# A change to a kernel

A Trainium2 kernel in Tile for eight cores. Each change is traced through the code before it is run; then its result is given, and at the end why.

## The inputs

From the reference program:

~~~python
kernel_name = 'mk_conv_preact_d4_conv_nchw16_r4_77368a'
~~~

The reference program's inputs, by name, type and shape, before any split over the cores:

~~~text
x: bfloat16 [8, 16, 128, 128]
L0_conv_w_experts: bfloat16 [3, 16, 16, 3, 3]
L0_conv_bias: bfloat16 [16]
L0_conv_fc_w: bfloat16 [3, 16]
L0_conv_fc_b: bfloat16 [3]
L1_conv_weight: bfloat16 [16, 1, 3, 3]
L3_conv_w1: bfloat16 [64, 128]
L3_conv_w2: bfloat16 [64, 64]
L3_conv_w3: bfloat16 [64, 64]
L3_conv_w4: bfloat16 [64, 64]
L3_conv_w5: bfloat16 [64, 64]
~~~

## The kernel

This version passes the check below.

~~~python
from contextlib import ExitStack
import numpy as np
import concourse.bass as bass
from concourse import mybir
from concourse.libnrt import PhysicalAddress, get_dma_mask_from_physical, logical_to_physical_core_id
from concourse.mybir import AluOpType as A, ActivationFunctionType as F
BF = mybir.dt.bfloat16
F32 = mybir.dt.float32
WP = 132
def input_shard_spec():
    return {"x": (("core_a", "core_b", "hbm"), None, None, None)}
def _bf16(a):
    return np.ascontiguousarray(a.astype(mybir.dt.np(BF)))
def _consts():
    p = np.arange(128)
    j, c = p // 16, p % 16
    same_c = (c[:, None] == c[None, :]).astype(np.float32)
    gm = ((c[:, None] // 2) == (c[None, :] // 2)).astype(np.float32) / 16.0
    dj = j[:, None] - j[None, :]
    ident = np.eye(128, dtype=np.float32)
    pz = np.arange(96)
    tz, cz, gz = pz // 48, (pz % 48) // 3, pz % 3
    ph = np.zeros((128, 96), np.float32)
    ph[cz, pz] = 1.0
    mk = np.zeros((128, 3, 8), np.float32)
    for dy in range(3):
        for jp in range(8):
            mk[:, dy, jp] = (j == jp + dy - 1)
    dc = (c[:, None] == np.arange(16)[None, :]).astype(np.float32)
    mh = np.zeros((128, 128), np.float32)
    mh[pz, np.where(tz == 1, 7, 0) * 16 + cz] = 1.0
    sel = np.zeros((128, 16), np.float32)
    row = np.arange(64)
    sel[row, (row // 32) * 8 + row % 8] = 1.0
    gs = (p[:, None] // 8 == np.arange(16)[None, :]).astype(np.float32)
    biga = np.concatenate([ident, gm, ph, same_c], 1)
    big = np.concatenate([mh, same_c * (dj >= 0), same_c * (dj <= 0), mk.reshape(128, 24), dc, sel, gs], 1)
    rd = np.zeros((16, 8, 128), np.float32)
    rb = np.zeros((16, 8, 128), np.float32)
    rh = np.zeros((16, 6, 96), np.float32)
    for d in range(8):
        rd[c, d, p] = (j == d)
        rb[c, d, p] = np.abs(j - d) <= 1
    for t in range(2):
        for g in range(3):
            rh[cz, 3 * t + g, pz] = (tz == t) & (gz == g)
    small = np.concatenate([rd.reshape(16, -1), rh.reshape(16, -1), rb.reshape(16, -1)], 1)
    h = np.arange(128)
    cnt1 = np.minimum(h + 8, 127) - np.maximum(h - 8, 0) + 1
    hh = 8 * np.arange(16)[None, :] + j[:, None]
    cnt = cnt1[hh][:, :, None] * cnt1[None, None, :] / 289.0 - 1.0
    return dict(biga=_bf16(biga), big=_bf16(big), small=_bf16(small), cnt=_bf16(cnt.reshape(128, 2048)))
def _flat(t):
    return t.rearrange("p a b -> p (a b)")
def _shift3(ap, off, n):
    f = _flat(ap)
    return bass.AP(f.tensor, f.offset + off, [list(f.ap[0]), [1, 3], [1, n]])
def kernel(tc, ins, outs):
    nc = tc.nc
    POOLQ = (3,)
    order = (
        "P00 N10 N20 P10 V00A M00D1 P50 V10D E001 P40 V500 V501 M10D1 M50D1 E101 P30 V40D E501 P51 V300 V301 "
        "M40D1 P01 M30D1 E401 V51D P11 E301 P41 V01D V11A P60 M51D1 M01G1 V411 V410 E511 M11D1 P20 M41D1 V60D "
        "E411 P42 E111 V20D M60G1 P52 E011 V420 P70 M20D1 V421 V52D E201 P31 V70D E601 M52G1 P21 V31A P12 "
        "M42D1 M70D1 V21D P02 E701 P61 M31G1 V12A V02D E422 M21D1 M02D2 V61D P53 E212 P43 V53D M61G1 P32 V43D "
        "E022 P22 V32D P03 M53G1 E611 P13 M43D1 M32D1 V22A P71 V03D E321 P62 V13D M03G1 P33 E432 V71D F20 "
        "V33A M13D1 M22D1 M71G1 O20 E221 V62D P23 E032 V23D M62G1 F00 E711 M33D1 M23D1 P72 O00 E232 V72D F10 "
        "E621 M72D1 P63 O10 E721 P73 V630 V631 V73A M63D1 E631 M73D1 F30 E731 F40 O30 O40 "
    )
    cdata = _consts()
    K = {k: nc.inline_tensor(v, name="k_" + k) for k, v in cdata.items()}
    out = outs[0]
    xi = ins["x"][0]
    V, S, T, G, Q = nc.vector, nc.scalar, nc.tensor, nc.gpsimd, nc.sync
    with (
        tc.sbuf_pool(name="cst", bufs=1) as cp,
        tc.sbuf_pool(name="act", bufs=1) as ap,
        tc.sbuf_pool(name="sm", bufs=1) as sp,
        tc.sbuf_pool(name="mlp", bufs=3) as mp,
        tc.manual_schedule(),
        ExitStack() as late,
        ExitStack() as front,
    ):
        def cst(name, shape, dt=BF):
            return cp.tile(shape, dt, name="c_" + name)
        def small(name, n=1, dt=F32):
            return sp.tile([128, n], dt, name=name)
        XR = ap.tile([128, 16, 128], BF, name="XR")
        X0 = ap.tile([128, 16, WP], BF, name="X0")
        ZS = ap.tile([32, 16, WP], BF, name="ZS")
        ZX = ap.tile([96, 16, WP], BF, name="ZX")
        E0 = cst("e0", [16, 3, 16, 9])
        CA = cst("ca", [128, cdata["biga"].shape[1]])
        C16 = cst("c16", [16, cdata["small"].shape[1]])
        CB = cst("cb", [128, cdata["big"].shape[1]])
        SW = cst("sw", [16, 13])
        fcb = cst("fcb", [128, 3])
        w1n = cst("w1n", [64, 128])
        WN = [cst(f"wn{l}", [64, 2, 64]) for l in (2, 3, 4)]
        w5n = cst("w5n", [64, 2, 64])
        CNT = cst("cnt", [128, 16, 128])
        Q.dma_start(out=XR[:], in_=xi.rearrange("c (r j) w -> j c r w", j=8))
        w_e = ins["L0_conv_w_experts"]
        Q.dma_start(out=E0[:], in_=w_e[:, :, :, :, :].rearrange("n o c a b -> c n o (a b)"))
        Q.dma_start(out=C16[:], in_=K["small"][:, :])
        Q.dma_start(out=CA[:], in_=K["biga"][:, :])
        warm = small("warm", 2)
        V.memset(warm[:], 0.0)
        S.activation(warm[:, 0:1], warm[:, 1:2], F.Exp)
        xr = xi.rearrange("c (r j) w -> c r j w", j=8)
        S.dma_start(out=ZS[0:16, 1:16, 2:130], in_=xr[:, 0:15, 7, :])
        S.dma_start(out=ZS[16:32, 0:15, 2:130], in_=xr[:, 1:16, 0, :])
        S.dma_start(out=ZS[0:16, 0:1, 2:130], in_=xi[:, 1:2, :])
        S.dma_start(out=ZS[16:32, 15:16, 2:130], in_=xi[:, 126:127, :])
        Q.dma_start(out=CB[:], in_=K["big"][:, :])
        G.dma_start(out=SW[:, 0:3], in_=ins["L0_conv_fc_w"][:, :].rearrange("n c -> c n"))
        G.dma_start(out=SW[:, 3:4], in_=ins["L0_conv_bias"][:, None])
        G.dma_start(out=SW[:, 4:13], in_=ins["L1_conv_weight"][:, :, :, :].rearrange("c one a b -> c (one a b)"))
        G.dma_start(out=fcb[:], in_=ins["L0_conv_fc_b"][None, :].broadcast_to([128, 3]))
        G.dma_start(out=w1n[:], in_=ins["L3_conv_w1"][:, :])
        for wn, l in zip(WN, (2, 3, 4)):
            G.dma_start(out=wn[:], in_=ins[f"L3_conv_w{l}"][:, :].unsqueeze(1).broadcast_to([64, 2, 64]))
        G.dma_start(out=w5n[:], in_=ins["L3_conv_w5"][:, :].unsqueeze(1).broadcast_to([64, 2, 64]))
        G.dma_start(out=CNT[:], in_=K["cnt"][:, :].rearrange("p (r w) -> p r w", r=16))
        def cut(t, pos, n):
            pos[0] += n
            return t[:, pos[0] - n:pos[0]]
        pa_, pb_ = [0], [0]
        ID, gmb, phb, SC = cut(CA, pa_, 128), cut(CA, pa_, 128), cut(CA, pa_, 96), cut(CA, pa_, 128)
        MHL, VP, VN = cut(CB, pb_, 128), cut(CB, pb_, 128), cut(CB, pb_, 128)
        MK = cut(CB, pb_, 24).rearrange("p (a b) -> p a b", a=3)
        DC, SEL, GS = cut(CB, pb_, 16), cut(CB, pb_, 16), cut(CB, pb_, 16)
        VB = (VP, SC, VN)
        RD = C16[:, 0:1024].rearrange("c (d p) -> c d p", d=8)
        RH = C16[:, 1024:1600].rearrange("c (d p) -> c d p", d=6)
        RB = C16[:, 1600:2624].rearrange("c (d p) -> c d p", d=8)
        HZ = cst("hz", [128, 640])
        V.memset(HZ[:], 0.0)
        mhalf = small("mhalf", 2)
        V.memset(mhalf[:, 0:1], -0.5)
        V.memset(mhalf[:, 1:2], 0.5)
        one = small("one")
        V.memset(one[:], 1.0)
        ones = cst("ones", [128, 128], F32)
        V.memset(ones[:], 1.0)
        onec = cst("onec", [128, 1])
        V.memset(onec[:], 1.0)
        EPS = small("EPS", 2)
        V.memset(EPS[:, 0:1], 0.0)
        V.memset(EPS[:, 1:2], 1e-5)
        Y = ap.tile([128, 16, WP], BF, name="Y")
        ZY = ap.tile([96, 16, WP], BF, name="ZY")
        X1 = ap.tile([128, 16, 128], BF, name="X1")
        X2 = ap.tile([128, 18, 144], BF, name="X2")
        X3 = ap.tile([128, 16, 128], BF, name="X3")
        H = ap.tile([128, 18, 128], BF, name="H")
        XN = ap.tile([128, 16, WP], BF, name="XN")
        H3 = ap.tile([128, 18, 128], BF, name="H3")
        WH0 = cst("wh0", [96, 8, 16])
        WF = cst("wf", [128, 2, 5, 128], F32)
        WS = cst("ws", [128, 2, 5, 128])
        W5 = cst("w5", [128, 2, 32])
        V.memset(ZS[:, :, 0:2], 0.0)
        V.memset(ZS[:, :, 130:132], 0.0)
        V.memset(WH0[:], 0.0)
        V.memset(Y[:, :, 0:2], 0.0)
        V.memset(Y[:, :, 130:132], 0.0)
        V.memset(ZY[:], 0.0)
        V.memset(X2[:, :, 0:8], 0.0)
        V.memset(X2[:, :, 136:144], 0.0)
        V.memset(X2[:, 0:18:17, 8:136], 0.0)
        for t in (H, H3):
            V.memset(t[:, 0:18:17, :], 0.0)
        V.memset(XN[:, :, 0:2], 0.0)
        V.memset(XN[:, :, 130:132], 0.0)
        V.memset(WF[:, :, 4, :], 0.0)
        V.memset(W5[:], 0.0)
        if True:
            pa = front.enter_context(tc.psum_pool(name="pa", bufs=1))
            pr = front.enter_context(tc.psum_pool(name="pr", bufs=6))
            SMP = pa.tile([128, 512], F32, name="SMP")
            SM, PW = SMP[:, 0:128], SMP[:, 128:512]
            DUM = pa.tile([128, 512], F32, name="DUM")
            def acc_tile():
                return pr.tile([128, 512], F32, name="acc")
            def heat(n, w=384):
                for _ in range(n):
                    T.matmul(DUM[:, 0:w], HZ[:, 0:128], HZ[:, 128:128 + w], start=True, stop=True)
            def rows(q):
                return slice(4 * q, 4 * q + 4)
            def stat_pre(bn, mm, bias=None):
                V.bn_aggr(mm[:], bn[:].rearrange("p a b -> p (a b)"))
                if bias is not None:
                    V.tensor_scalar(mm[:, 0:1], mm[:, 0:1], bias, None, A.add)
                V.scalar_tensor_tensor(mm[:, 1:2], mm[:, 0:1], mm[:, 0:1], mm[:, 1:2], A.mult, A.add)
            def variance(ve, ms):
                V.scalar_tensor_tensor(ve[:], ms[:, 0:1], ms[:, 0:1], ms[:, 1:2], A.mult, A.subtract, reverse1=True)
            def stat_post(ps, tag):
                ms, ve = small("ms" + tag, 2), small("ve" + tag)
                V.tensor_tensor(ms[:], ps, EPS[:], A.add)
                variance(ve, ms)
                return ms, ve
            def power(ve, tag, k=0):
                rs = small("rs" + tag)
                G.tensor_tensor(rs[:], ve[:], mhalf[:, k:k + 1], A.pow)
                return rs
            ME = cst("me", [128, 3, 3, 8, 16])
            MH = cst("mh", [96, 3, 2, 16])
            EV = E0[:].rearrange("c n o d -> c n d o")
            pj = [acc_tile() for b in range(4)]
            def expand(jp):
                dys = [dy for dy in range(3) if 0 <= jp + dy - 1 < 8]
                o_ap = pj[jp // 3][:, (jp % 3) * 144:(jp % 3) * 144 + 144]
                for i, dy in enumerate(dys):
                    T.matmul(o_ap, RD[:, jp + dy - 1, :], EV[:, :, dy * 3:dy * 3 + 3, :],
                             start=(i == 0), stop=(i == len(dys) - 1))
            def me_copy(b):
                n = min(3, 8 - 3 * b)
                S.copy(ME[:, :, :, 3 * b:3 * b + n, :].rearrange("p n d j o -> p (n d) j o"),
                       pj[b][:, :144 * n].rearrange("p (j m o) -> p m j o", j=n, o=16))
            def x0_copy(q):
                S.copy(X0[:, rows(q), 2:130], XR[:, rows(q), :])
            bn0 = sp.tile([128, 3, 6], F32, name="bn0")
            for q in range(3):
                V.bn_stats(bn0[:, q, :], _flat(XR[:, rows(q), :]))
            SA = small("SA", 2)
            junk = mp.tile([128, 512], BF, name="junk")
            S.activation(X0[:, rows(3), 2:130], XR[:, rows(3), :], F.Copy, accum_out=SA[:, 0:1])
            S.activation(junk[:], _flat(XR[:, rows(3), :]), F.Square, accum_out=SA[:, 1:2])
            GMF = cst("gmf", [128, 224], F32)
            S.copy(GMF[:], CA[:, 128:352])
            GM, PH = GMF[:, 0:128], GMF[0:16, 128:224]
            GK, GM75 = cst("gk", [128, 128], F32), cst("gm75", [128, 128], F32)
            S.mul(GK[:], CA[:, 128:256], 1.0 / 2048.0)
            S.mul(GM75[:], CA[:, 128:256], 0.75)
            heat(22)
            for jp in range(6):
                expand(jp)
            mm0, mt = small("mm0", 2), small("mt")
            stat_pre(bn0, mm0)
            T.matmul(SM[:, 0:2], GK[:], SA[:], start=True, stop=False)
            T.matmul(SM[:, 0:2], GM75[:], mm0[:], start=False, stop=True)
            T.matmul(pj[3][:, 96:109], SC[0:16, :], SW[:], start=True, stop=True)
            for jp in range(6, 8):
                expand(jp)
            fcs = small("fcs", 6)
            me_copy(0)
            me_copy(1)
            S.mul(fcs[:, 3:6], fcb[:], 1.0 / 128.0)
            S.mul(fcs[:, 0:3], pj[3][:, 96:99], 0.125)
            wrep = small("wrep", 13)
            S.copy(wrep[:], pj[3][:, 96:109])
            ac = [acc_tile() for q in range(4)]
            def id0(q):
                T.matmul(ac[q][:], ID, XR[:, rows(q), :], start=True, stop=False)
            id0(0)
            id0(1)
            for t in range(2):
                for g in range(3):
                    T.matmul(pj[3][0:96, 48 * t:48 * t + 48], RH[:, 3 * t + g, :], EV[:, :, 6 * t + g, :],
                             start=(g == 0), stop=(g == 2))
            T.matmul(pj[3][:, 128:192], w1n[:], CA[0:64, 0:64], start=True, stop=True)
            me_copy(2)
            G.tensor_copy(X0[:, :, 1:2], XR[:, :, 1:2])
            G.tensor_copy(X0[:, :, 130:131], XR[:, :, 126:127])
            G.tensor_copy(ZS[:, :, 1:2], ZS[:, :, 3:4])
            G.tensor_copy(ZS[:, :, 130:131], ZS[:, :, 128:129])
            Q.dma_start(out=_flat(ZX[:])[:, 1:2111], in_=_shift3(ZS[:], 0, 2110))
            V.tensor_scalar(mt[:], SA[:, 0:1], 1.0 / 2048.0, None, A.mult)
            V.scalar_tensor_tensor(mt[:], mm0[:, 0:1], 0.75, mt[:], A.mult, A.add)
            V.tensor_copy(X0[:, rows(0), 2:130], XR[:, rows(0), :])
            ms0, ve0 = stat_post(SM[:, 0:2], "0")
            S.copy(MH[:].rearrange("p n t o -> p t n o"), pj[3][0:96, 0:96].rearrange("p (t n o) -> p t n o", t=2, n=3))
            rs0 = power(ve0, "0")
            GR = [(0, 1), (2, 3), (4, 5), (6,), (7,)]
            box = [ap.tile([128, 4, 4 * len(g), 128], BF, name=f"box{i}") for i, g in enumerate(GR)]
            own = nc.partition_id(engines=[mybir.EngineType.Pool, mybir.EngineType.SP])
            cc = late.enter_context(tc.collective(replica_groups=[list(range(8))], shared_outs=[b[:] for b in box], sems=5))
            cc.wait_entry_barrier(synchronizes=[])
            pool_ = small("pool_")
            V.tensor_tensor(pool_[:], mt[:], ms0[:, 0:1], A.subtract)
            fp = small("fp", 3)
            V.tensor_scalar(fp[:], fcs[:, 0:3], pool_[:], None, A.mult)
            ex = small("ex", 4)
            V.tensor_copy(ex[:, 3:4], ms0[:, 0:1])
            mb = small("mb", 2, BF)
            V.tensor_copy(mb[:, 0:1], ms0[:, 0:1])
            w1T = cst("w1T", [128, 64])
            S.copy(w1T[:], pj[3][:, 128:192])
            b0 = wrep[:, 3:4]
            fr = small("fr", 3)
            V.scalar_tensor_tensor(fr[:], fp[:], rs0[:], fcs[:, 3:6], A.mult, A.add)
            V.tensor_copy(X0[:, rows(1), 2:130], XR[:, rows(1), :])
            lg = SM[:, 16:19]
            T.matmul(lg, ones[:], fr[:], start=True, stop=True)
            for t in range(2):
                for g in range(3):
                    T.matmul(DUM[0:96, 480:481], RH[:, 3 * t + g, :], SW[:, 4 + 6 * t + g:5 + 6 * t + g],
                             start=(t + g == 0), stop=(t + g == 3))
            T.matmul(DUM[0:16, 384:448], GS, w1T[:], start=True, stop=True)
            id0(2)
            id0(3)
            heat(3)
            nm = small("nm")
            V.tensor_reduce(nm[:], lg, mybir.AxisListType.X, A.max, negate=True)
            smx = small("smx")
            S.activation(ex[:, 0:3], lg, F.Exp, bias=nm[:], accum_out=smx[:])
            w1b = sp.tile([16, 64], BF, name="w1b")
            S.copy(w1b[:], DUM[0:16, 384:448])
            x0_copy(2)
            w1hf = small("w1hf")
            S.copy(w1hf[0:96, :], DUM[0:96, 480:481])
            V.reciprocal(smx[:], smx[:])
            V.tensor_scalar(ex[:, 0:3], ex[:, 0:3], smx[:], rs0[:], A.mult, A.mult)
            T.matmul(SM[0:96, 24:28], PH, ex[0:16, :], start=True, stop=True)
            W0 = cst("w0", [128, 3, 128])
            exh = sp.tile([96, 4], F32, name="exh")
            def mix(n, dst, src, e):
                if n == 0:
                    V.tensor_scalar(dst, src, e[:, 0:1], None, A.mult)
                else:
                    V.scalar_tensor_tensor(dst, src, e[:, n:n + 1], dst, A.mult, A.add)
            def mix_dx(n, a, b):
                mix(n, _flat(W0[:, a:b, :]), ME[:, n, a:b].rearrange("p d j o -> p (d j o)"), ex)
            mix_dx(0, 0, 1)
            mix_dx(0, 1, 3)
            mix_dx(1, 0, 1)
            mix_dx(2, 0, 1)
            V.tensor_copy(exh[:], SM[0:96, 24:28])
            mix_dx(1, 1, 3)
            mix(0, WH0[:, 0:8:7, :], MH[:, 0], exh)
            mix_dx(2, 1, 3)
            mix(1, WH0[:, 0:8:7, :], MH[:, 1], exh)
            V.tensor_copy(mb[0:96, 1:2], exh[:, 3:4])
            mix(2, WH0[:, 0:8:7, :], MH[:, 2], exh)
            WHf = _flat(WH0[:])
            bn1 = sp.tile([128, 4, 6], F32, name="bn1")
            bias0 = small("bias0")
            def main0(q, dx):
                for i in dx:
                    T.matmul(ac[q][:], W0[:, i, :], X0[:, rows(q), 1 + i:129 + i], start=False, stop=False)
            def halo0(q):
                T.matmul(ac[q][:], WHf, ZX[:, rows(q), 2:130], start=False, stop=True)
            for q in range(4):
                main0(q, (0,))
            main0(0, (1, 2))
            main0(1, (1, 2))
            halo0(0)
            halo0(1)
            for i in range(3):
                T.matmul(SM[:, 32:33], W0[:, i, :], mb[:, 0:1], start=(i == 0), stop=False)
            T.matmul(SM[:, 32:33], WHf, mb[0:96, 1:2], start=False, stop=True)
            for q in (2, 3):
                main0(q, (1, 2))
                halo0(q)
            V.bn_stats(bn1[:, 0, :], ac[0][:])
            V.bn_stats(bn1[:, 1, :], ac[1][:])
            V.scalar_tensor_tensor(bias0[:], SM[:, 32:33], -1.0, b0, A.mult, A.add)
            for q in (2, 3):
                V.bn_stats(bn1[:, q, :], ac[q][:])
            ORD = (0, 2, 1, 3, 4, 6, 5, 7)
            pA, pC = acc_tile(), acc_tile()
            for d in range(8):
                T.matmul(pA[:, 64 * d:64 * d + 64], RB[:, ORD[d], :], w1b[:], start=True, stop=True)
            for d in range(8):
                T.matmul(pC[:, 64 * d:64 * d + 64], RD[:, ORD[d], :], w1b[:], start=True, stop=True)
            for i in range(3):
                T.matmul(PW[:, 128 + 64 * i:192 + 64 * i], _flat(WN[i][:]), CA[0:64, 0:64], start=True, stop=True)
            T.matmul(PW[:, 320:336], _flat(w5n[:]), SEL[0:64, :], start=True, stop=True)
            for q in range(4):
                S.activation(_flat(X1[:, rows(q), :]), ac[q][:], F.Identity, bias=bias0[:])
            E1 = cst("e1", [128, 3, 8], F32)
            e1t = cst("e1t", [128, 3, 8], F32)
            w1s = wrep[:, 4:13].rearrange("p (a b) -> p a b", a=3)
            for dy in range(3):
                tgt = E1 if dy == 0 else e1t
                G.tensor_tensor(tgt[:], MK[:, dy].unsqueeze(1).broadcast_to([128, 3, 8]),
                                w1s[:, dy].unsqueeze(2).broadcast_to([128, 3, 8]), A.mult)
                if dy:
                    G.tensor_tensor(E1[:], E1[:], e1t[:], A.add)
            W1u = cst("w1u", [128, 24, 16])
            G.tensor_tensor(W1u[:], _flat(E1[:]).unsqueeze(2).broadcast_to([128, 24, 16]),
                            DC.unsqueeze(1).broadcast_to([128, 24, 16]), A.mult)
            ac = [acc_tile() for q in range(4)]
            def res1(q):
                T.matmul(ac[q][:], ID, X1[:, rows(q), :], start=True, stop=False)
            res1(0)
            res1(1)
            mm1 = small("mm1", 2)
            stat_pre(bn1, mm1, bias0[:])
            T.matmul(SM[:, 40:42], GM, mm1[:], start=True, stop=True)
            res1(2)
            res1(3)
            ms1, ve1 = stat_post(SM[:, 40:42], "1")
            rs1 = power(ve1, "1")
            heat(5)
            for q in (0, 1, 3):
                S.activation(Y[:, rows(q), 2:130], X1[:, rows(q), :], F.Abs, scale=-1.0, bias=ms1[:, 0:1])
            S.copy(WF[:, :, 0:4:2, :], pA[:].rearrange("p (u k f) -> p u k f", u=2, k=2))
            ta = mp.tile([128, 4, 128], BF, name="ta")
            V.tensor_scalar(ta[:], X1[:, rows(2), :], ms1[:, 0:1], None, A.subtract)
            W1 = cst("w1", [128, 3, 128])
            V.tensor_scalar(_flat(W1[:]), _flat(W1u[:]), rs1[:], None, A.mult)
            V.scalar_tensor_tensor(Y[:, rows(2), 2:130], ta[:], -1.0, ta[:], A.mult, A.max)
            ZYf = _flat(ZY[:])
            HN = 8 * WP
            Q.dma_start(out=ZYf[0:48, 133:133 + HN - WP - 2], in_=_shift3(Y[112:128], 0, HN - WP - 2))
            G.dma_start(out=ZYf[48:96, 1:1 + HN - 2], in_=_shift3(Y[0:16], WP, HN - 2))
            Q.dma_start(out=ZYf[0:48, HN + 1:2 * HN - 1], in_=_shift3(Y[112:128], HN - WP, HN - 2))
            G.dma_start(out=ZYf[48:96, HN + 1:2 * HN - WP - 1], in_=_shift3(Y[0:16], HN + WP, HN - WP - 2))
            T.matmul(SM[0:96, 48:49], PH, rs1[0:16, :], start=True, stop=True)
            rsh = sp.tile([96, 1], F32, name="rsh")
            V.tensor_copy(rsh[:], SM[0:96, 48:49])
            W1H = cst("w1hl", [96, 128])
            V.tensor_scalar(W1H[:], MHL[0:96, :], w1hf[0:96, :], rsh[:], A.mult, A.mult)
            def main1(q):
                for i in range(3):
                    T.matmul(ac[q][:], W1[:, i, :], Y[:, rows(q), 1 + i:129 + i], start=False, stop=False)
            def halo1(q):
                T.matmul(ac[q][:], W1H[:], ZY[:, rows(q), 2:130], start=False, stop=True)
            main1(0)
            main1(1)
            main1(2)
            halo1(0)
            halo1(1)
            main1(3)
            halo1(2)
            halo1(3)
            S.mul(WF[:, :, 1:4:2, :], pC[:].rearrange("p (u k f) -> p u k f", u=2, k=2), -1.0)
            S.copy(WF[:, 0, 4, 0:64], pC[:, 448:512])
            S.copy(WF[:, 1, 4, 64:128], pC[:, 0:64])
            WT = []
            for i in range(3):
                pt = PW[:, 128 + 64 * i:192 + 64 * i]
                wt = cst(f"wt{i}", [128, 2, 64])
                S.copy(wt[:, 0, :], pt)
                S.mul(wt[:, 1, :], pt, -1.0)
                WT.append(wt)
            p5 = PW[:, 320:336]
            for k in range(2):
                for sg in range(2):
                    S.mul(W5[64 * k:64 * k + 64, sg, 16 * k:16 * k + 16], p5[64 * k:64 * k + 64, :], (0.025, -0.025)[sg])
            SQ = small("SQ", 10)
            V.memset(SQ[:, 8:9], 0.0)
            V.memset(SQ[:, 9:10], 2048.0 * 1e-5)
            s2, s16 = {}, {}
            for q in range(4):
                s2[q] = cst(f"s2{q}", [128, 4, 144])
            def x2(q):
                return X2[:, 1 + 4 * q:5 + 4 * q, :]
            def add2(e, q):
                e.tensor_tensor(s2[q][:, :, 0:142], x2(q)[:, :, 0:142], x2(q)[:, :, 1:143], A.add)
            def evac2(q):
                S.activation(x2(q)[:, :, 8:136], ac[q][:].rearrange("p (a b) -> p a b", a=4), F.Identity,
                             accum_out=SQ[:, 2 * q:2 * q + 1])
            def square(q):
                S.activation(junk[:], ac[q][:], F.Square, accum_out=SQ[:, 2 * q + 1:2 * q + 2])
            CL = small("CL", 4)
            for i in range(3):
                for hf in range(2):
                    T.matmul(PW[64 * hf:64 * hf + 64, 336 + i:337 + i], WT[i][0:64, 1, :], onec[0:64, :], start=True, stop=True)
            for i in range(4):
                T.matmul(PW[32 * i:32 * i + 32, 339:340], W5[:, 1, :], onec[:], start=True, stop=True, tile_position=(0, 32 * i))
            for q in range(4):
                evac2(q)
            S.copy(CL[:], PW[:, 336:340])
            for q in range(4):
                square(q)
            av = [acc_tile() for q in range(4)]
            WH17 = (0,)
            def x17(q):
                V.tensor_tensor(H[:, 1 + 4 * q:5 + 4 * q, :], H[:, 1 + 4 * q:5 + 4 * q, :], x2(q)[:, :, 16:144], A.add)
            def xpart(q, i, lo, start=False):
                o = av[q][:].rearrange("p (r w) -> p r w", r=4)[:, lo:4, :]
                T.matmul(o, VB[i], X2[:, 4 * q + i + lo:4 * q + i + 4, 16:144], start=start, stop=False)
            def xsum(q):
                for i in (1, 2, 0):
                    xpart(q, i, 1 if q == 1 and i == 0 else 0, start=(i == 1))
            def vsum(q):
                for i in range(3):
                    T.matmul(av[q][:], VB[i], H[:, 4 * q + i:4 * q + i + 4, :], start=(q in WH17 and i == 0), stop=False)
                if q == 0:
                    xpart(0, 2, 3)
            def wide(q, k, st={}):
                if k == 0:
                    st[q] = mp.tile([128, 4, 144], BF, name="s4"), mp.tile([128, 4, 144], BF, name="s8")
                a4, a8 = st[q]
                if k == 0:
                    V.tensor_tensor(a4[:, :, 0:140], s2[q][:, :, 0:140], s2[q][:, :, 2:142], A.add)
                elif k == 1:
                    V.tensor_tensor(a8[:, :, 0:136], a4[:, :, 0:136], a4[:, :, 4:140], A.add)
                else:
                    V.tensor_tensor(H[:, 1 + 4 * q:5 + 4 * q, :], a8[:, :, 0:128], a8[:, :, 8:136], A.add)
            cl = [CL[:, i:i + 1] for i in range(3)]
            b5 = CL[:, 3:4]
            add2(G, 2)
            add2(G, 3)
            add2(V, 0)
            wide(0, 0)
            add2(V, 1)
            wide(0, 1)
            wide(1, 0)
            wide(0, 2)
            wide(1, 1)
            x17(0)
            wide(1, 2)
            wide(2, 0)
            wide(3, 0)
            wide(2, 1)
            wide(3, 1)
            for q in (1, 2, 3):
                xsum(q)
            vsum(0)
            T.matmul(SM[:, 52:62], GK[:], SQ[:], start=True, stop=True)
            ms2, ve2 = small("ms2", 2), small("ve2")
            DM = cst("dm", [128, 128])
            V.tensor_reduce(ms2[:], SM[:, 52:62].rearrange("p (q s) -> p s q", s=2), mybir.AxisListType.X, A.add)
            wide(2, 2)
            variance(ve2, ms2)
            sd2 = power(ve2, "2", 1)
            c0, c0r = small("c0"), small("c0r")
            G.tensor_scalar(c0[:], ms2[:, 0:1], -289.0, None, A.mult)
            V.tensor_scalar(DM[:], ID, ms2[:, 0:1], -289.0, A.mult, A.mult)
            wide(3, 2)
            sq, sqf, rq, rq2 = small("sq", 1, BF), small("sqf"), small("rq"), small("rq2")
            V.tensor_scalar(sq[:], sd2[:], 289.0, None, A.mult)
            V.tensor_copy(sqf[:], sq[:])
            DS = cst("ds", [128, 128])
            V.tensor_scalar(DS[:], ID, sqf[:], None, A.mult)
            V.reciprocal(rq[:], sqf[:])
            V.tensor_scalar(rq2[:], rq[:], rq[:], None, A.mult)
            G.tensor_tensor(c0r[:], c0[:], rq[:], A.mult)
            def edges(t, r0, n):
                return t[:, r0:r0 + n, :].rearrange("p r (g e) -> p r g e", e=8)[:, :, 0:16:15, :]
            def mpass(q):
                o = av[q][:].rearrange("p (r w) -> p r w", r=4)
                lo, n = (1, 3) if q == 0 else (0, 3) if q == 3 else (0, 4)
                T.matmul(edges(o, lo, n), DM[:], edges(CNT, 4 * q + lo, n), start=False, stop=False)
                if q in (0, 3):
                    T.matmul(o[:, q, :], DM[:], CNT[:, 5 * q, :], start=False, stop=False)
            def close(q):
                T.matmul(av[q][:], DS[:], X2[:, 1 + 4 * q:5 + 4 * q, 8:136], start=False, stop=True)
            vsum(1)
            for q in range(4):
                mpass(q)
            vsum(2)
            close(0)
            close(1)
            close(2)
            vsum(3)
            close(3)
            heat(5)
            bn3 = sp.tile([128, 4, 6], F32, name="bn3")
            for q in range(4):
                V.bn_stats(bn3[:, q, :], av[q][:])
                S.activation(_flat(X3[:, rows(q), :]), av[q][:], F.Identity, scale=rq[:], bias=c0r[:])
            def normalize(q, e=V):
                if e is V:
                    e.tensor_scalar(XN[:, rows(q), 2:130], X3[:, rows(q), :], m3[:], None, A.subtract)
                else:
                    e.tensor_scalar(XN[:, rows(q), 2:130], X3[:, rows(q), :], one[:], m3[:], A.mult, A.subtract)
                t3 = mp.tile([128, 4, 128], BF, name="t3")
                e.tensor_tensor(t3[:], XN[:, rows(q), 1:129], XN[:, rows(q), 3:131], A.add)
                e.tensor_tensor(H3[:, 1 + 4 * q:5 + 4 * q, :], t3[:], XN[:, rows(q), 2:130], A.add)
            mm3 = small("mm3", 2)
            stat_pre(bn3, mm3, c0[:])
            T.matmul(SM[:, 72:74], GM, mm3[:], start=True, stop=True)
            ms3, ve3, m3 = small("ms3", 2), small("ve3"), small("m3")
            V.tensor_copy(ms3[:], SM[:, 72:74])
            V.tensor_scalar(m3[:], SM[:, 72:73], rq[:], None, A.mult)
            variance(ve3, ms3)
            heat(10)
            V.tensor_scalar(ve3[:], ve3[:], rq2[:], 1e-5, A.mult, A.add)
            rs3 = power(ve3, "3b")
            normalize(0)
            for q in POOLQ:
                normalize(q, G)
            for u in range(2):
                for a, b in ((0, 2), (2, 5)):
                    S.activation(_flat(WS[:, u, a:b, :]), _flat(WF[:, u, a:b, :]), F.Copy, scale=rs3[:])
        OUT = ap.tile([128, 4, 512], BF, name="OUT")
        front.close()
        with tc.psum_pool(name="pm", bufs=4) as pm, tc.sbuf_pool(name="hh", bufs=1) as hp:
            order_of = []
            def send(g):
                us, n = GR[g], len(order_of)
                order_of.append(g)
                q, nj, j0 = us[0] // 2, 4 * len(us), 4 * (us[0] % 2)
                inc = {}
                for arm in tc.SwitchCoreId([mybir.EngineType.Pool], n=256):
                    rank = arm.logical % 8
                    root = logical_to_physical_core_id(arm.logical - rank, arm.node_id_4, trn_type="TRN2")
                    pa = PhysicalAddress.from_phys(root)
                    es = [e for e in range(16) if get_dma_mask_from_physical(arm.pa.phys, root) >> e & 1]
                    per = len(es) // nj
                    if rank:
                        inc[rank] = per * nj
                    tr = []
                    for j in range(nj):
                        p0 = 16 * (j0 + j)
                        d = dict(rid=pa.rid, pnc=pa.pnc, write_sem=cc.sems[g].sem)
                        tr.append(bass.RemoteDMATransfer(
                            dma_engine_mask=sum(1 << e for e in es[per * j:per * j + per]),
                            pieces=[([OUT[p0:p0 + 16, q, 128 * r:128 * r + 128]],
                                     [bass.Dst(box[g][16 * rank:16 * rank + 16, r, j, :], **d)]) for r in range(4)]))
                    if rank:
                        cc.remote_dma_fused(tr)
                with tc.If(own == 0):
                    for k in range(4):
                        h0 = 32 * q + 8 * k + j0
                        (Q if k < 4 - n else G).dma_start(out=out[0, :, h0:h0 + nj, :].rearrange("c j w -> j c w"),
                                    in_=OUT[16 * j0:16 * j0 + 16 * nj, q, 128 * k:128 * k + 128])
                    cc.wait_inc(cc.sems[g], sum(inc.values()), acquire=[box[g][:]])
                    ov = out[1:8, :, 32 * q:32 * q + 32, :]
                    if len(us) == 2:
                        Q.dma_start(out=ov.rearrange("a c h w -> (a c) (h w)"), in_=box[g][16:128].rearrange("p r j w -> p (r j w)"))
                    else:
                        ov = ov.rearrange("a c (r jj j) w -> (a c) r jj (j w)", jj=2, j=4)[:, :, us[0] % 2, :]
                        Q.dma_start(out=ov, in_=box[g][16:128].rearrange("p r j w -> p r (j w)"))
            HT = [hp.tile([128, 8, 2, 512], BF, name=f"h{c}") for c in "xme"]
            ps_, po_ = {}, {}
            def span(t, u, n=1):
                return t[:, u:u + n].rearrange("p u k f -> p (u k f)")
            last_ = {}
            def after_split(first):
                slots.append(None)
                old = slots[-5] if len(slots) > 4 else None
                for v in old or ():
                    tc.add_manual_dep(first.ins, v.ins.name, mybir.DependencyInfo(mybir.DependencyClass.Sync, mybir.DependencyReason.DATA), reason="slot reuse")
            slots, slot_of = [], {}
            def step_p(u8, l):
                q, u = u8 // 2, u8 % 2
                ps = ps_[u8] = pm.tile([128, 2, 512], F32, name="ps")
                mms = []
                if l == 0:
                    for k in range(2):
                        mm = [(WS[:, u, 2 * k + 1, :], XN[:, 4 * q:4 * q + 4, 2:130]), (WS[:, u, 2 * k, :], H3[:, 1 + 4 * q:5 + 4 * q, :])]
                        if u == k:
                            mm.append((WS[:, u, 4, :], H3[:, 4 * q + 2 * u:4 * q + 2 * u + 4, :]))
                        for i, (w, r) in enumerate(mm):
                            mms.append(T.matmul(ps[:, k, :], w, r, start=(i == 0), stop=(i == len(mm) - 1)))
                else:
                    w = WT[l - 1]
                    for i, (sg, t) in enumerate(zip((0, 1, 0), HT)):
                        for b in range(2):
                            for a in range(2):
                                sl = slice(64 * a, 64 * a + 64)
                                mms.append(T.matmul(ps[64 * (b ^ a):64 * (b ^ a) + 64, a, :], w[sl, sg, :], t[sl, u8, b ^ a, :],
                                                    start=(i == 0), stop=(i == 2)))
                after_split(mms[0])
                last_[u8] = mms[-1]
                slot_of[u8] = len(slots) - 1
            def step_v(u8, l, how):
                if how in "01":
                    dst, src = HT[0][:, u8, int(how), :], ps_[u8][:, int(how), :]
                else:
                    dst, src = span(HT[0], u8), _flat(ps_[u8][:])
                if how in "A1" and l == 0:
                    v = S.copy(dst, src)
                elif how in "A1":
                    v = S.activation(dst, src, F.Identity, bias=cl[l - 1])
                elif l == 0:
                    v = V.tensor_copy(dst, src)
                else:
                    v = V.tensor_scalar(dst, src, cl[l - 1], None, A.add)
                if how in "01":
                    if how == "0" and l == 0:
                        tc.declare_no_dep(v.ins, last_[u8].ins, reason="other bank")
                    mates = slots[slot_of[u8]] or []
                    for m in mates:
                        tc.declare_no_dep(v.ins, m.ins, reason="other bank")
                    slots[slot_of[u8]] = mates + [v]
            def step_f(g):
                po_[g] = pm.tile([128, 2, 512], F32, name="ps")[:, 0, :]
                mms = []
                for i, (sg, ti) in enumerate(((0, 0), (1, 1), (0, 2))):
                    for u in GR[g]:
                        for s_i in range(2):
                            o = 64 * (u % 2) + 32 * s_i
                            mms.append(T.matmul(po_[g][o:o + 32], W5[:, sg, :], HT[ti][:, u, s_i, :],
                                                start=(i == 0), stop=(i == 2), tile_position=(0, o)))
                after_split(mms[0])
            def step_o(g):
                q, u = GR[g][0] // 2, GR[g][0] % 2
                p = slice(64 * u, 64 * u + 64 * len(GR[g]))
                V.scalar_tensor_tensor(OUT[p, q, :], po_[g][p], b5[p, :], _flat(X3[p, rows(q), :]), A.add, A.add)
                send(g)
            for step in order.split():
                k, a = step[0], int(step[1])
                if k == "P":
                    step_p(a, int(step[2]))
                elif k == "V":
                    step_v(a, int(step[2]), step[3])
                elif k == "M":
                    n = int(step[4])
                    (G if step[3] == "G" else V).tensor_scalar(span(HT[1], a, n), span(HT[0], a, n), 0.0, None, A.min)
                elif k == "E":
                    n = int(step[3])
                    S.activation(span(HT[2], a, n), span(HT[1], a, n), F.Exp)
                elif k == "N":
                    normalize(a)
                elif k == "F":
                    step_f(a)
                elif k == "O":
                    step_o(a)
~~~

## The check

Each version is built for the chip and then run in the instruction-level simulator with its race detector on. The run must end, and the outputs must be finite and agree with the reference within bounds. A version can fail by a data race, a semaphore race, a deadlock, NaN or inf, wrong values, a read of memory that it has not written, or a refusal by the build. The simulator fills memory that was never written with NaN and refuses most reads of bytes that still belong to an earlier tile. Tile gives a tile its slot at its first write; tiles of one tag take their slots in the order in which the code first writes them, while other ready work may be reordered; a deadlock over slots is found when the kernel is built.

## Change 1, to the kernel above

~~~diff
--- before.py
+++ after.py
@@ -59,13 +59,13 @@
     nc = tc.nc
     POOLQ = (3,)
     order = (
-        "P00 N10 N20 P10 V00A M00D1 P50 V10D E001 P40 V500 V501 M10D1 M50D1 E101 P30 V40D E501 P51 V300 V301 "
-        "M40D1 P01 M30D1 E401 V51D P11 E301 P41 V01D V11A P60 M51D1 M01G1 V411 V410 E511 M11D1 P20 M41D1 V60D "
-        "E411 P42 E111 V20D M60G1 P52 E011 V420 P70 M20D1 V421 V52D E201 P31 V70D E601 M52G1 P21 V31A P12 "
-        "M42D1 M70D1 V21D P02 E701 P61 M31G1 V12A V02D E422 M21D1 M02D2 V61D P53 E212 P43 V53D M61G1 P32 V43D "
-        "E022 P22 V32D P03 M53G1 E611 P13 M43D1 M32D1 V22A P71 V03D E321 P62 V13D M03G1 P33 E432 V71D F20 "
-        "V33A M13D1 M22D1 M71G1 O20 E221 V62D P23 E032 V23D M62G1 F00 E711 M33D1 M23D1 P72 O00 E232 V72D F10 "
-        "E621 M72D1 P63 O10 E721 P73 V630 V631 V73A M63D1 E631 M73D1 F30 E731 F40 O30 O40 "
+        "P00 P10 V00A M00D1 P50 V10D E001 P40 V500 V501 M10D1 M50D1 E101 P30 V40D E501 P51 V300 V301 M40D1 "
+        "P01 M30D1 E401 V51D P11 E301 P41 V01D V11A P60 M51D1 M01G1 V411 V410 E511 M11D1 P20 M41D1 V60D E411 "
+        "P42 E111 V20D M60G1 P52 E011 V420 P70 M20D1 V421 V52D E201 P31 V70D E601 M52G1 P21 V31A P12 M42D1 "
+        "M70D1 V21D P02 E701 P61 M31G1 V12A V02D E422 M21D1 M02D2 V61D P53 E212 P43 V53D M61G1 P32 V43D E022 "
+        "P22 V32D P03 M53G1 E611 P13 M43D1 M32D1 V22A P71 V03D E321 P62 V13D M03G1 P33 E432 V71D F20 V33A "
+        "M13D1 M22D1 M71G1 O20 E221 V62D P23 E032 V23D M62G1 F00 E711 M33D1 M23D1 P72 O00 E232 V72D F10 E621 "
+        "M72D1 P63 O10 E721 P73 V630 V631 V73A M63D1 E631 M73D1 F30 E731 F40 O30 O40 "
     )
     cdata = _consts()
     K = {k: nc.inline_tensor(v, name="k_" + k) for k, v in cdata.items()}
@@ -152,7 +152,6 @@
         ZY = ap.tile([96, 16, WP], BF, name="ZY")
         X1 = ap.tile([128, 16, 128], BF, name="X1")
         X2 = ap.tile([128, 18, 144], BF, name="X2")
-        X3 = ap.tile([128, 16, 128], BF, name="X3")
         H = ap.tile([128, 18, 128], BF, name="H")
         XN = ap.tile([128, 16, WP], BF, name="XN")
         H3 = ap.tile([128, 18, 128], BF, name="H3")
@@ -169,15 +168,14 @@
         V.memset(X2[:, :, 0:8], 0.0)
         V.memset(X2[:, :, 136:144], 0.0)
         V.memset(X2[:, 0:18:17, 8:136], 0.0)
-        for t in (H, H3):
-            V.memset(t[:, 0:18:17, :], 0.0)
+        V.memset(H[:, 0:18:17, :], 0.0)
         V.memset(XN[:, :, 0:2], 0.0)
         V.memset(XN[:, :, 130:132], 0.0)
         V.memset(WF[:, :, 4, :], 0.0)
         V.memset(W5[:], 0.0)
         if True:
+            pr = front.enter_context(tc.psum_pool(name="pr", bufs=6))
             pa = front.enter_context(tc.psum_pool(name="pa", bufs=1))
-            pr = front.enter_context(tc.psum_pool(name="pr", bufs=6))
             SMP = pa.tile([128, 512], F32, name="SMP")
             SM, PW = SMP[:, 0:128], SMP[:, 128:512]
             DUM = pa.tile([128, 512], F32, name="DUM")
@@ -188,8 +186,10 @@
                     T.matmul(DUM[:, 0:w], HZ[:, 0:128], HZ[:, 128:128 + w], start=True, stop=True)
             def rows(q):
                 return slice(4 * q, 4 * q + 4)
-            def stat_pre(bn, mm, bias=None):
+            def stat_pre(bn, mm, bias=None, both=None):
                 V.bn_aggr(mm[:], bn[:].rearrange("p a b -> p (a b)"))
+                if both is not None:
+                    V.tensor_tensor(mm[:], mm[:], both, A.add)
                 if bias is not None:
                     V.tensor_scalar(mm[:, 0:1], mm[:, 0:1], bias, None, A.add)
                 V.scalar_tensor_tensor(mm[:, 1:2], mm[:, 0:1], mm[:, 0:1], mm[:, 1:2], A.mult, A.add)
@@ -476,8 +476,8 @@
             def xsum(q):
                 for i in (1, 2, 0):
                     xpart(q, i, 1 if q == 1 and i == 0 else 0, start=(i == 1))
-            def vsum(q):
-                for i in range(3):
+            def vsum(q, part=(0, 1, 2)):
+                for i in part:
                     T.matmul(av[q][:], VB[i], H[:, 4 * q + i:4 * q + i + 4, :], start=(q in WH17 and i == 0), stop=False)
                 if q == 0:
                     xpart(0, 2, 3)
@@ -518,18 +518,20 @@
             wide(2, 2)
             variance(ve2, ms2)
             sd2 = power(ve2, "2", 1)
-            c0, c0r = small("c0"), small("c0r")
-            G.tensor_scalar(c0[:], ms2[:, 0:1], -289.0, None, A.mult)
+            CE, RQ, c0r = small("CE", 2), small("RQ", 2), small("c0r")
+            c0, rq = CE[:, 0:1], RQ[:, 0:1]
+            sq, sqf = small("sq", 1, BF), small("sqf")
+            G.tensor_scalar(sq[:], sd2[:], 289.0, 0.0, A.mult, A.add)
+            G.tensor_copy(sqf[:], sq[:])
             V.tensor_scalar(DM[:], ID, ms2[:, 0:1], -289.0, A.mult, A.mult)
             wide(3, 2)
-            sq, sqf, rq, rq2 = small("sq", 1, BF), small("sqf"), small("rq"), small("rq2")
-            V.tensor_scalar(sq[:], sd2[:], 289.0, None, A.mult)
-            V.tensor_copy(sqf[:], sq[:])
             DS = cst("ds", [128, 128])
-            V.tensor_scalar(DS[:], ID, sqf[:], None, A.mult)
-            V.reciprocal(rq[:], sqf[:])
-            V.tensor_scalar(rq2[:], rq[:], rq[:], None, A.mult)
-            G.tensor_tensor(c0r[:], c0[:], rq[:], A.mult)
+            V.tensor_scalar(DS[:], ID, sd2[:], 289.0, A.mult, A.mult)
+            V.reciprocal(rq, sqf[:])
+            G.tensor_scalar(c0, ms2[:, 0:1], -289.0, 0.0, A.mult, A.add)
+            G.tensor_tensor(c0r[:], c0, rq, A.mult)
+            G.tensor_tensor(RQ[:, 1:2], rq, rq, A.mult)
+            G.tensor_scalar(CE[:, 1:2], sqf[:], sqf[:], 1e-5, A.mult, A.mult)
             def edges(t, r0, n):
                 return t[:, r0:r0 + n, :].rearrange("p r (g e) -> p r g e", e=8)[:, :, 0:16:15, :]
             def mpass(q):
@@ -543,41 +545,51 @@
             vsum(1)
             for q in range(4):
                 mpass(q)
-            vsum(2)
+            vsum(2, (0, 1))
             close(0)
             close(1)
+            vsum(2, (2,))
             close(2)
             vsum(3)
             close(3)
             heat(5)
             bn3 = sp.tile([128, 4, 6], F32, name="bn3")
             for q in range(4):
-                V.bn_stats(bn3[:, q, :], av[q][:])
-                S.activation(_flat(X3[:, rows(q), :]), av[q][:], F.Identity, scale=rq[:], bias=c0r[:])
-            def normalize(q, e=V):
-                if e is V:
-                    e.tensor_scalar(XN[:, rows(q), 2:130], X3[:, rows(q), :], m3[:], None, A.subtract)
+                st = V.bn_stats(bn3[:, q, :], av[q][:])
+                ev = S.activation(XN[:, rows(q), 2:130], av[q][:].rearrange("p (r w) -> p r w", r=4), F.Identity, scale=rq, bias=c0r[:])
+                tc.declare_no_dep(ev.ins, st.ins, reason="two reads")
+            def sums(q, e, k, st={}):
+                if k == 0:
+                    st[q] = mp.tile([128, 4, 128], BF, name="t3")
+                    e.tensor_tensor(st[q][:], XN[:, rows(q), 1:129], XN[:, rows(q), 3:131], A.add)
                 else:
-                    e.tensor_scalar(XN[:, rows(q), 2:130], X3[:, rows(q), :], one[:], m3[:], A.mult, A.subtract)
-                t3 = mp.tile([128, 4, 128], BF, name="t3")
-                e.tensor_tensor(t3[:], XN[:, rows(q), 1:129], XN[:, rows(q), 3:131], A.add)
-                e.tensor_tensor(H3[:, 1 + 4 * q:5 + 4 * q, :], t3[:], XN[:, rows(q), 2:130], A.add)
+                    e.tensor_tensor(H3[:, 1 + 4 * q:5 + 4 * q, :], st[q][:], XN[:, rows(q), 2:130], A.add)
+            sums(0, G, 0)
+            sums(0, G, 1)
             mm3 = small("mm3", 2)
-            stat_pre(bn3, mm3, c0[:])
+            stat_pre(bn3, mm3, both=CE[:])
             T.matmul(SM[:, 72:74], GM, mm3[:], start=True, stop=True)
-            ms3, ve3, m3 = small("ms3", 2), small("ve3"), small("m3")
-            V.tensor_copy(ms3[:], SM[:, 72:74])
-            V.tensor_scalar(m3[:], SM[:, 72:73], rq[:], None, A.mult)
+            sums(1, V, 0)
+            ms3, ve3 = small("ms3", 2), small("ve3")
+            V.tensor_tensor(ms3[:], SM[:, 72:74], RQ[:], A.mult)
             variance(ve3, ms3)
             heat(10)
-            V.tensor_scalar(ve3[:], ve3[:], rq2[:], 1e-5, A.mult, A.add)
             rs3 = power(ve3, "3b")
-            normalize(0)
-            for q in POOLQ:
-                normalize(q, G)
-            for u in range(2):
-                for a, b in ((0, 2), (2, 5)):
-                    S.activation(_flat(WS[:, u, a:b, :]), _flat(WF[:, u, a:b, :]), F.Copy, scale=rs3[:])
+            m3 = ms3[:, 0:1]
+            M3 = small("M3", 2, BF)
+            S.copy(XN[:, 8:16, 1:131:129], m3.unsqueeze(2).broadcast_to([128, 8, 2]))
+            S.copy(M3[:, 0:1], m3)
+            S.mul(H3[:, 0:18:17, :], m3.unsqueeze(2).broadcast_to([128, 2, 128]), 3.0)
+            sums(1, V, 1)
+            S.activation(H3[:, 1:9, 0:128:127], H3[:, 1:9, 0:128:127], F.Identity, bias=m3)
+            V.tensor_tensor(M3[:, 1:2], m3, M3[:, 0:1], A.subtract)
+            sums(2, V, 0)
+            V.tensor_scalar(_flat(WS[:, 0, 0:2, :]), _flat(WF[:, 0, 0:2, :]), rs3[:], None, A.mult)
+            S.activation(_flat(WS[:, 0, 2:5, :]), _flat(WF[:, 0, 2:5, :]), F.Copy, scale=rs3[:])
+            S.activation(_flat(WS[:, 1, :, :]), _flat(WF[:, 1, :, :]), F.Copy, scale=rs3[:])
+            sums(2, V, 1)
+            sums(3, V, 0)
+            sums(3, V, 1)
         OUT = ap.tile([128, 4, 512], BF, name="OUT")
         front.close()
         with tc.psum_pool(name="pm", bufs=4) as pm, tc.sbuf_pool(name="hh", bufs=1) as hp:
@@ -619,6 +631,14 @@
                         Q.dma_start(out=ov, in_=box[g][16:128].rearrange("p r j w -> p r (j w)"))
             HT = [hp.tile([128, 8, 2, 512], BF, name=f"h{c}") for c in "xme"]
             ps_, po_ = {}, {}
+            cl0 = small("cl0")
+            W4 = small("W4", 8)
+            G.memset(W4[:, 0:4], -1.0)
+            BI = pm.tile([128, 2, 512], F32, name="ps")
+            def bias_l0():
+                for i in range(2):
+                    T.matmul(BI[:, 0, 2 * i:2 * i + 2], WS[:, 0, 3 - i, :], M3[:], start=True, stop=True)
+                V.scalar_tensor_tensor(W4[:, 4:8], BI[:, 0, 0:4], 1.0, W4[:, 0:4], A.mult, A.mult, accum_out=cl0[:])
             def span(t, u, n=1):
                 return t[:, u:u + n].rearrange("p u k f -> p (u k f)")
             last_ = {}
@@ -627,7 +647,7 @@
                 old = slots[-5] if len(slots) > 4 else None
                 for v in old or ():
                     tc.add_manual_dep(first.ins, v.ins.name, mybir.DependencyInfo(mybir.DependencyClass.Sync, mybir.DependencyReason.DATA), reason="slot reuse")
-            slots, slot_of = [], {}
+            slots, slot_of = [None], {}
             def step_p(u8, l):
                 q, u = u8 // 2, u8 % 2
                 ps = ps_[u8] = pm.tile([128, 2, 512], F32, name="ps")
@@ -637,6 +657,8 @@
                         mm = [(WS[:, u, 2 * k + 1, :], XN[:, 4 * q:4 * q + 4, 2:130]), (WS[:, u, 2 * k, :], H3[:, 1 + 4 * q:5 + 4 * q, :])]
                         if u == k:
                             mm.append((WS[:, u, 4, :], H3[:, 4 * q + 2 * u:4 * q + 2 * u + 4, :]))
+                        if k and len(slots) == 1:
+                            bias_l0()
                         for i, (w, r) in enumerate(mm):
                             mms.append(T.matmul(ps[:, k, :], w, r, start=(i == 0), stop=(i == len(mm) - 1)))
                 else:
@@ -655,14 +677,11 @@
                     dst, src = HT[0][:, u8, int(how), :], ps_[u8][:, int(how), :]
                 else:
                     dst, src = span(HT[0], u8), _flat(ps_[u8][:])
-                if how in "A1" and l == 0:
-                    v = S.copy(dst, src)
-                elif how in "A1":
-                    v = S.activation(dst, src, F.Identity, bias=cl[l - 1])
-                elif l == 0:
-                    v = V.tensor_copy(dst, src)
+                b = cl[l - 1] if l else cl0[:]
+                if how in "A1":
+                    v = S.activation(dst, src, F.Identity, bias=b)
                 else:
-                    v = V.tensor_scalar(dst, src, cl[l - 1], None, A.add)
+                    v = V.tensor_scalar(dst, src, b, None, A.add)
                 if how in "01":
                     if how == "0" and l == 0:
                         tc.declare_no_dep(v.ins, last_[u8].ins, reason="other bank")
@@ -683,7 +702,8 @@
             def step_o(g):
                 q, u = GR[g][0] // 2, GR[g][0] % 2
                 p = slice(64 * u, 64 * u + 64 * len(GR[g]))
-                V.scalar_tensor_tensor(OUT[p, q, :], po_[g][p], b5[p, :], _flat(X3[p, rows(q), :]), A.add, A.add)
+                V.scalar_tensor_tensor(OUT[p, q, :].rearrange("p (r w) -> p r w", r=4), po_[g][p].rearrange("p (r w) -> p r w", r=4), b5[p, :],
+                                       XN[p, rows(q), 2:130], A.add, A.add)
                 send(g)
             for step in order.split():
                 k, a = step[0], int(step[1])
@@ -697,8 +717,6 @@
                 elif k == "E":
                     n = int(step[3])
                     S.activation(span(HT[2], a, n), span(HT[1], a, n), F.Exp)
-                elif k == "N":
-                    normalize(a)
                 elif k == "F":
                     step_f(a)
                 elif k == "O":
~~~

### Trace

1. Hunks in order.
- `order` loses N10 and N20.
- X3 goes, and so does the memset of H3 rows 0 and 17.
- Pools `pr` (6 banks) and `pa` (2 banks) swap their order of entry.
- `stat_pre` gains `both`, and `vsum` gains `part`.
- The constants c0 and rq move to CE and RQ; sq and sqf are now computed on Pool.
- The `vsum(2)` matmuls are split around two closes.
- The av evacuation now writes XN directly and carries `declare_no_dep(ev.ins, st.ins, reason="two reads")`.
- `normalize` becomes `sums`; the m3 padding writes and M3 are new.
- cl0, W4, BI and `bias_l0` are new, and `slots` starts as `[None]`.
- `step_v` adds cl0 at layer 0. `step_o` reads XN instead of X3. The N branch goes.

2. PSUM space. `pr` and `pa` together still hold 6 + 2 = 8 banks; only positions change. After `front.close()`, `pm` takes 4 slots of 2 banks, which is 8 banks. Nothing grows.

3. Do the new statistics keep their meaning? `both=CE[:]` adds c0 to the mean and `sqf*sqf*1e-5` to the variance. Then mm3[1] = mean² + var + sqf²·1e-5. After GM, `V.tensor_tensor(ms3[:], SM[:, 72:74], RQ[:], A.mult)` scales by rq and rq². Since rq = 1/sqf, the epsilon becomes 1e-5, and `variance` gives E2 − mean². This agrees with the old chain. That instruction has one PSUM input, which the engine allows.

4. Is every CE and RQ byte written before it is read? CE[0] comes from `G.tensor_scalar(c0, ...)`, CE[1] from the last Pool line, RQ[0] from the reciprocal and RQ[1] from `G.tensor_tensor(RQ[:, 1:2], rq, rq, A.mult)`. All precede `stat_pre` in the code, and Tile tracks these tiles. DS is ID·sd2·289 rounded to bf16, the same value that sq holds.

5. The split `vsum(2)`: parts 0 and 1, then `close(0)` and `close(1)`, then part 2, then `close(2)` with stop. Each av tile is its own bank, so accumulation in bank 2 is not cut by work in banks 0 and 1. The start flag stays with `xpart` at i = 1.

6. Evacuation. `V.bn_stats(bn3[:, q, :], av[q][:])` and `S.activation(XN[...], av[q][:]...)` read the same bank. For q = 0 both become ready after `close(0)`, and the declared absence of a dependency leaves them unordered. The Trainium skill's PSUM page says that VectorE and ScalarE reads of one bank × quadrant at once raise a collision on silicon, reads against reads included. Whether the simulator's detector counts two reads is not visible in the printed lines. This stays a possible fault. No bytes are changed by either read, so no ordinary data race arises from it.

7. Padding. XN is now un-centred, x3 rather than x3 − m3, so zero padding of the centred field must become m3. In `sums`, output column w reads XN columns w+1, w+2 and w+3, so pads are columns 1 and 130.
- q = 0 and 1 read zero pads, and the later activation adds m3 to columns 0 and 127 of H3 rows 1..8.
- q = 2 and 3: `XN[:, 8:16, 1:131:129]` gives columns 1 and 130 the value m3 before `sums(2, V, 0)`.
- H3 rows 0 and 17 receive 3·m3, which is the row sum of three pads.
The pads are right on all four quarters. The t3 tag has 3 slots and q = 3 is the fourth tile; it waits for q = 0's, whose last reader is a Pool instruction already issued. No cycle.

8. Slots of `pm`. At P00, ps is first written at k = 0, and BI when `k and len(slots) == 1` holds at k = 1. First-write order is P00, BI, P10, P50, P40, P30, P51. P40 takes BI's slot; P30 takes P00's; P51 takes P10's. In the list, P51 has index 6 and looks back to index 2, P10, which matches. P40 looks at index 0 and P30 at index 1, both None, and V00A is not a split evacuation, so nothing is lost. BI's reader comes early on VectorE. No deadlock.

9. BI flags. Two matmuls with start set share a bank, at columns 0:2 and 2:4. Each start clears bits, not data, and neither group accumulates further, so both results stand.

10. Does the bias equal what centring removed? Write s = Σ_c rs3·w1b[c,f]·m3[c]. For an output row d, box weights (RB, |j−d| ≤ 1, plus the halo slot 4) cover three rows, and H3 of a constant field m3 is 3·m3. The box therefore contributes 9·s. The centre slot is −pC on XN and contributes −s. The excess over the centred result is 8·s, so cl0 must be −8·s.

11. What `bias_l0` computes. For i = 0 it uses `WS[:, 0, 3, :]`, the negated centre for d = 1, 3: columns 0 and 1 sum to −s (bf16 m3 plus its residual). For i = 1 it uses `WS[:, 0, 2, :]`, the box for d = 1, 3, whose three rows lie inside the block: columns 2 and 3 sum to +3·s, because the moving operand M3 is m3, not 3·m3. The weights come from `G.memset(W4[:, 0:4], -1.0)` alone; no printed line writes W4[:, 2:4] again.

12. Hence cl0 = −(−s) − (3·s) = −2·s. Is a factor 3 supplied elsewhere? `S.copy(M3[:, 0:1], m3)` and `V.tensor_tensor(M3[:, 1:2], m3, M3[:, 0:1], A.subtract)` carry none, and `S.mul(..., 3.0)` goes only to H3. The box columns lack weight −3. Layer 0 keeps 6·s of uncorrected mean at every pixel.

13. Size of the error. m3 is a group mean after a biased conv and an absolute-value branch, so generally nonzero; w1b sums eight weights, and 6·s is divided by the group deviation. The error passes through exp and five layers, scaled by 0.1 overall into the output. It is finite and systematic; whether tolerance could hide it rests on bounds not printed.

14. The rest. `step_o` reads XN 2:130, which still holds x3 and matches the old X3. cl0 is written on VectorE before V00A reads it, with a tracked dependency. `sp` is still open when cl0 and W4 are made.

15. Weighing. The missing factor of three holds on every schedule and gives finite wrong hidden values. The two unordered reads of step 6 are possible only under a detector that counts read pairs. Forecast: the run ends and the outputs miss the reference, with a bank conflict as the second candidate.

Verdict before the run: it gives wrong values (chance of passing: 6 in 100).

### Result

The version failed with a data race.

~~~text
concourse.bass_interp.WorkerRaceCondition: Worker process crashed during simulation: 1 (exit code 1), 3 (exit code 1), 4 (exit code 1), 5 (exit code 1), 6 (exit code 1), 7 (exit code 1), 8 (exit code 1)
Worker 1 raised bass_rust.PsumBankConflict: PSUM bank conflict (core 0): Activation READ(acc_527) and the earlier PE WRITE(acc_527) both use PSUM bank 1, partitions 0-31, and nothing orders them: the earlier instruction is PE instruction #339 and engine Activation is only synchronized with PE instructions through #325. Two engines may not access one 2048-byte PSUM bank within the same 32-partition quadrant at the same time, reads included and whether or not their bytes overlap (here partitions 0-127 on PE and 0-127 on Activation): the bank is one single-ported RAM per partition and the hardwar [cut]
Prior Instruction I-603 :  PE Matmult out=[dt.float32@acc_527_set:[[512, 128], [1, 512]]] in=[dt.bfloat16@X2_163_set+152:[[2592, 128], [144, 4], [1, 128]], dt.bfloat16@c_ds_585_set:[[128, 128], [1, 128]]] start_tensor_calc=False stop_tensor_calc=True tile_size=(128, 128) tile_position=(0, 0) ldweights=False  update:S[PE_88]+=3 layer=timed_kernel
Current Instruction I-618 : ACT Activation wait:S[Pool_88]>=19 out=[dt.bfloat16@XN_165_set+2:[[2112, 128], [132, 4], [1, 128]]] in=[dt.float32@acc_527_set:[[512, 128], [1, 512]], dt.float32@c0r_578_set:[[1, 128], [1, 1]], dt.float32@RQ_577_set:[[2, 128], [1, 1]], 0] func=ActivationFunctionType.Identity  update:S[Activation_88]++1 layer=timed_kernel
Prior Instruction Traceback:
File "kernel.py", line 549, in kernel
close(0)
~~~

## Trying a fix

The message sets I-618, the ACT evacuation of acc_527, against I-603, the matmul of `close(0)`, PE instruction #339. Activation is synchronized with PE only through #325 and its printed wait is on Pool alone; the text is cut after that. In the code `close(0)` writes the bank, `bn_stats` reads it, then the activation reads it. Likely the activation's edge to `bn_stats` carried the order after the matmul, so the added `tc.declare_no_dep(ev.ins, st.ins, reason="two reads")` removed both orders. A repair must order it behind both; a wait on PE alone would leave two readers in one bank. Dropping the declaration does this for all four quarters. Separately, steps 10 to 12 hold: `W4[:, 2:4]` needs -3, since s - 3·3s = -8s.

~~~diff
--- before.py
+++ after.py
@@ -558,5 +558,4 @@
                 st = V.bn_stats(bn3[:, q, :], av[q][:])
                 ev = S.activation(XN[:, rows(q), 2:130], av[q][:].rearrange("p (r w) -> p r w", r=4), F.Identity, scale=rq, bias=c0r[:])
-                tc.declare_no_dep(ev.ins, st.ins, reason="two reads")
             def sums(q, e, k, st={}):
                 if k == 0:
@@ -634,5 +633,6 @@
             cl0 = small("cl0")
             W4 = small("W4", 8)
-            G.memset(W4[:, 0:4], -1.0)
+            G.memset(W4[:, 0:2], -1.0)
+            G.memset(W4[:, 2:4], -3.0)
             BI = pm.tile([128, 2, 512], F32, name="ps")
             def bias_l0():
~~~

The statistics and the evacuation of each `av` tile return to the tracked order that the passing kernel had, so both the printed pair and the pair of readers close. The two memsets fill disjoint columns and give `cl0` the value -8s. No tile, slot or bank is added. What remains is rounding of the un-centred `XN`, the meaning of `accum_out` in `bias_l0`, and an ordering fault later in the kernel that the first stop hid; passing is more likely than not. Chance of passing: 83 in 100.

The patched version passed the check.

The run confirms both hunks together; neither was tested alone, so it does not prove that the -3 was needed to pass, and nothing was run on a chip. Dropping the declaration cures the conflict. It gives up the overlap of `bn_stats` and the evacuation on one bank, which the change wanted and the bank rule forbids. The try marks as likely how the order behind the matmul was lost, since the builder's record is not printed. It asks for more than the rule does where it says that a repair must order the evacuation behind both: it must come after the matmul, but the two readers may use the bank in either order.

## Why change 1 failed

The deciding rule is in the message and in the Trainium skill's PSUM page: two engines may not use one bank in one quadrant at once, reads included. Before the change no declaration stood between `bn_stats` and the evacuation, and the tracked order let the matmul and the two readers use the bank only in turn. With the added `tc.declare_no_dep(ev.ins, st.ins, reason="two reads")` nothing ordered the evacuation behind the matmul of `close(0)` either, and that is the pair that the message reports.

A chip could be harmed: that page gives `PSUM_COLLISION` and mostly wrong data for a colliding reader, and an early read would take an unfinished sum.

The trace in hindsight. Step 6 quoted the right line but stated that "For q = 0 both become ready after `close(0)`". It assumed that the evacuation kept its own order behind PE and asked only about the two reads. Its claim that no ordinary race follows rests on that assumption. What should have been asked is which edge still orders `ev` behind `T.matmul(av[q][:], DS[:], ...)` once the edge to `st` is gone; the other operands, `rq` and `c0r`, come from VectorE and Pool and give no order behind that matmul.

The step also cited the page's rule that colliding reads count, then treated the pair as a doubt about the detector. With the rule alone, the unordered pair was already a conflict, and the bank conflict, which step 15 put second, should have ranked first.

The arithmetic of steps 10 to 12 holds, and the patched version supplies the missing weight. Whether that fault alone would exceed the bounds was not run.

To carry over. When a change adds `declare_no_dep` between two readers of a PSUM tile, check what else orders the later reader behind the matmul that wrote it, and remember that on trn2 two engines' reads of one bank and quadrant collide as well when they happen at the same time.
